# A change to a kernel

A Trainium2 kernel in Tile for eight cores. Each change is traced through the code before it is run; then its result is given, and at the end why.

## The inputs

From the reference program:

~~~python
kernel_name = 'mk_seq_preln_d1_jaxref_r8_2ee3ad'
_drawn_inputs = setup_float32
def setup_float32(seed: int=0):
    np.random.seed(seed)
    _w = jnp.asarray
    def _L0_attn_setup():
        import jax, jax.numpy as jnp
        import numpy as np
        HIDDEN = 256
        KEY = 256
        EPS = 1e-05
        key = jax.random.key(0)
        k1, k2, k3 = jax.random.split(key, 3)
        B, S = (4, 256)
        x = jax.random.normal(k1, (B, S, HIDDEN), dtype=jnp.float32)
        bq = 1.0 / np.sqrt(HIDDEN)
        qkv = jax.random.uniform(k2, (HIDDEN, KEY * 3), minval=-bq, maxval=bq, dtype=jnp.float32)
        bo = 1.0 / np.sqrt(KEY)
        o_proj = jax.random.uniform(k3, (KEY, HIDDEN), minval=-bo, maxval=bo, dtype=jnp.float32)
        gamma = jnp.ones((HIDDEN,), dtype=jnp.float32)
        beta = jnp.zeros((HIDDEN,), dtype=jnp.float32)
        return {'x': x, 'qkv': qkv, 'o_proj': o_proj, 'gamma': gamma, 'beta': beta}
    _L0_attn_in = _L0_attn_setup()
    def _L0_ffn_setup():
        import jax, jax.numpy as jnp
        import numpy as np
        HIDDEN = 256
        NUM_EXPERTS = 8
        TOP_K = 2
        MOE_INTER = 176
        SHARED_INTER = 704
        def _silu_and_mul(gu):
            i = gu.shape[-1] // 2
            return jax.nn.silu(gu[:, :i]) * gu[:, i:]
        key = jax.random.key(0)
        ks = jax.random.split(key, 7)
        s = 0.02
        return {'hidden_states': jax.random.normal(ks[0], (2, 256, HIDDEN), dtype=jnp.float32), 'gate_w': jax.random.normal(ks[1], (NUM_EXPERTS, HIDDEN), dtype=jnp.float32) * s, 'shared_gate_w': jax.random.normal(ks[2], (1, HIDDEN), dtype=jnp.float32) * s, 'shared_gate_up_w': jax.random.normal(ks[3], (2 * SHARED_INTER, HIDDEN), dtype=jnp.float32) * s, 'shared_down_w': jax.random.normal(ks[4], (HIDDEN, SHARED_INTER), dtype=jnp.float32) * s, 'w13': jax.random.normal(ks[5], (NUM_EXPERTS, 2 * MOE_INTER, HIDDEN), dtype=jnp.float32) * s, 'w2': jax.random.normal(ks[6], (NUM_EXPERTS, HIDDEN, MOE_INTER), dtype=jnp.float32) * s}
    _L0_ffn_in = _L0_ffn_setup()
    _d = {'L0_attn_x': _L0_attn_in['x'], 'L0_attn_qkv': _L0_attn_in['qkv'], 'L0_attn_o_proj': _L0_attn_in['o_proj'], 'L0_attn_gamma': _L0_attn_in['gamma'], 'L0_attn_beta': _L0_attn_in['beta'], 'L0_ffn_gate_w': _L0_ffn_in['gate_w'], 'L0_ffn_shared_gate_w': _L0_ffn_in['shared_gate_w'], 'L0_ffn_shared_gate_up_w': _L0_ffn_in['shared_gate_up_w'], 'L0_ffn_shared_down_w': _L0_ffn_in['shared_down_w'], 'L0_ffn_w13': _L0_ffn_in['w13'], 'L0_ffn_w2': _L0_ffn_in['w2']}
    _x0 = _d['L0_attn_x']
    _d['L0_attn_x'] = jax.random.normal(jax.random.fold_in(jax.random.key(0), 1), (4, 1024, 256), dtype=_x0.dtype)
    del _x0
    return _d
def setup_float32(seed=0):
    import zlib
    import numpy as np
    out = dict(_drawn_inputs(seed))
    spreads = {'L0_attn_gamma': (1.0, 0.6), 'L0_attn_beta': (0.0, 0.565)}
    factors = {'L0_attn_o_proj': 2.682,
     'L0_ffn_gate_w': 8.0,
     'L0_ffn_shared_gate_w': 8.0,
     'L0_ffn_shared_gate_up_w': 7.926,
     'L0_ffn_shared_down_w': 7.932,
     'L0_ffn_w13': 8.0,
     'L0_ffn_w2': 8.0}
    for name, (base, spread) in spreads.items():
        noise = np.random.default_rng([zlib.crc32(name.encode()), seed]).standard_normal(out[name].shape)
        drawn = base * np.exp(spread * noise) if base else spread * noise
        out[name] = jnp.asarray(drawn.astype(out[name].dtype))
    for name, factor in factors.items():
        out[name] = (out[name] * factor).astype(out[name].dtype)
    return out
def setup_inputs():
    return {k: jnp.asarray(v).astype(jnp.bfloat16) for k, v in setup_float32(0).items()}
~~~

## The kernel

This version passes the check below.

~~~python
import numpy as np
from contextlib import ExitStack
import concourse.bass as bass
from concourse import mybir
from concourse.masks import make_identity
from concourse.libnrt import PhysicalAddress, get_dma_mask_from_physical, logical_to_physical_core_id
F32 = mybir.dt.float32
BF16 = mybir.dt.bfloat16
ALU = mybir.AluOpType
ACTF = mybir.ActivationFunctionType
AX = mybir.AxisListType
NEG = -1.0e30
EPS = 1e-5
NCH = 17
C1 = 1.0 / np.sqrt(1.0 + EPS)
C2 = 1.0 / (1.0 + EPS)
def input_shard_spec():
    return {"L0_attn_x": (("core_a", "core_b"), None, None)}
class Plan:
    HOP = 190
    def __init__(self, nbanks):
        self.ops = []
        self.nbanks = nbanks
        self.lastw = {}
        self.readers = {}
    def op(self, engs, fn, r=(), w=(), banks=(), pri=0, keep=0, lat=0):
        i = len(self.ops)
        deps = set()
        r = list(r) + []
        for k in r:
            if k in self.lastw:
                deps.add(self.lastw[k])
        for k in w:
            if k in self.lastw:
                deps.add(self.lastw[k])
            deps.update(self.readers.get(k, ()))
        deps.discard(i)
        for k in w:
            self.lastw[k] = i
            self.readers[k] = []
        for k in r:
            self.readers.setdefault(k, []).append(i)
        self.ops.append(dict(engs=engs, fn=fn, deps=deps, banks=list(banks), pri=pri, keep=keep, lat=lat))
        return i
    def schedule(self):
        ops = self.ops
        n = len(ops)
        succ = [[] for _ in range(n)]
        for i, o in enumerate(ops):
            for d in o["deps"]:
                succ[d].append(i)
        cp = [0.0] * n
        for i in reversed(range(n)):
            c = min(ops[i]["engs"].values()) + ops[i]["lat"]
            cp[i] = c + max([cp[j] + self.HOP / 2 for j in succ[i]], default=0.0)
        users = {}
        for i, o in enumerate(ops):
            for b in o["banks"]:
                users.setdefault(b, set()).add(i)
        left = {b: len(u) for b, u in users.items()}
        bank_end = {}
        free_at = [0.0] * self.nbanks
        held = set()
        eng_free = {}
        fin = [None] * n
        eng_of = [None] * n
        nd = [len(o["deps"]) for o in ops]
        ready = [i for i in range(n) if nd[i] == 0]
        order = []
        while ready:
            best = None
            cands = []
            for i in ready:
                o = ops[i]
                new = [b for b in o["banks"] if b not in held]
                if new and len(free_at) - len(new) < o["keep"]:
                    continue
                tb = sorted(free_at)[len(new) - 1] if new else 0.0
                bo = None
                for e, c in o["engs"].items():
                    t = max(eng_free.get(e, 0.0), tb)
                    for d in o["deps"]:
                        t = max(t, fin[d] + (self.HOP if eng_of[d] != e else (0 if e == "P" else 60)))
                    if bo is None or t + c < bo[2]:
                        bo = (e, t, t + c)
                cands.append((i, bo))
            assert cands, "no bank free"
            tmin = min(b[1] for _, b in cands)
            i, (e, t, f) = max((x for x in cands if x[1][1] <= tmin + 1), key=lambda x: (ops[x[0]]["pri"] + cp[x[0]], -x[0]))
            o = ops[i]
            for b in o["banks"]:
                if b not in held:
                    held.add(b)
                    free_at.sort()
                    k = max(j for j, v in enumerate(free_at) if v <= t)
                    free_at.pop(k)
            eng_free[e] = f
            fin[i] = f + o["lat"]
            eng_of[i] = e
            order.append((t, i, e))
            for b in o["banks"]:
                left[b] -= 1
                bank_end[b] = max(bank_end.get(b, 0.0), f)
                if left[b] == 0:
                    free_at.append(bank_end[b] + self.HOP)
            ready.remove(i)
            for j in succ[i]:
                nd[j] -= 1
                if nd[j] == 0:
                    ready.append(j)
        assert len(order) == n
        order.sort(key=lambda x: (x[0], x[1]))
        self.makespan = max(fin)
        return order
def kernel(tc, ins, outs):
    nc = tc.nc
    out = outs[0]
    x = ins["L0_attn_x"]
    qkv = ins["L0_attn_qkv"]
    oproj = ins["L0_attn_o_proj"]
    gamma = ins["L0_attn_gamma"]
    beta = ins["L0_attn_beta"]
    gate_w = ins["L0_ffn_gate_w"]
    sgate_w = ins["L0_ffn_shared_gate_w"]
    sgu = ins["L0_ffn_shared_gate_up_w"]
    sdn = ins["L0_ffn_shared_down_w"]
    w13 = ins["L0_ffn_w13"]
    w2 = ins["L0_ffn_w2"]
    kk = np.arange(256)[None, None, :]
    qq = np.arange(128)[None, :, None]
    pp_ = np.arange(2)[:, None, None]
    mask_np = np.where(kk <= qq + 128 * pp_, 0.0, NEG).astype(np.float32)
    mask_dram = nc.inline_tensor(mask_np, name="mask_tab")
    w13g = nc.dram_tensor("w13g", [2, 8, 176, 256], BF16)
    V, S, G, T = nc.vector, nc.scalar, nc.gpsimd, nc.tensor
    with ExitStack() as es:
        const = es.enter_context(tc.sbuf_pool(name="const", bufs=1))
        psum = es.enter_context(tc.psum_pool(name="psum", bufs=8))
        def sb(name, shape, dt=BF16):
            return const.tile(shape, dt, name=name)
        def bank():
            return psum.tile([128, 512], F32, name="bank")
        def bankb():
            return psum.tile([128, 1024], BF16, name="bank")
        xs = sb("xs", [128, 8, 256])
        xv = x[0].rearrange("(b p) h -> p b h", p=128)
        wqkv = sb("wqkv", [128, 2, 768])
        wo = sb("wo", [128, 2, 256])
        gb = sb("gb", [128, 4])
        gwn = sb("gwn", [9, 256])
        maskt = sb("maskt", [128, 256])
        guS = sb("guS", [128, 2, 1408])
        guE = sb("guE", [128, 2, 2, 1408])
        dnS = sb("dnS", [128, 5, 256])
        dnT = sb("dnT", [128, 12, 256])
        sdnn = sb("sdnn", [128, 2, 64])
        w2n = sb("w2n", [128, 2, 8, 176])
        ident = sb("ident", [128, 128])
        tiny = sb("tiny", [128, 2], F32)
        nc.sync.dma_start(out=xs[:, 0:2, :], in_=xv[:, 0:2, :])
        nc.scalar.dma_start(out=xs[:, 2:4, :], in_=xv[:, 2:4, :])
        nc.sync.dma_start(out=xs[:, 4:6, :], in_=xv[:, 4:6, :])
        nc.scalar.dma_start(out=xs[:, 6:8, :], in_=xv[:, 6:8, :])
        nc.scalar.dma_start(out=wqkv[:], in_=qkv[:, :].rearrange("(c p) n -> p c n", p=128))
        nc.sync.dma_start(out=wo[:], in_=oproj[:, :].rearrange("(c p) n -> p c n", p=128))
        make_identity(nc, ident[:])
        neghalf = sb("neghalf", [128, 4], F32)
        nc.gpsimd.memset(neghalf[:], -0.5)
        pid_g = nc.gpsimd.partition_id()
        par_g = pid_g % 2
        nc.gpsimd.dma_start(out=gb[:, 0:2], in_=gamma[:].rearrange("(c p) -> p c", p=128))
        nc.gpsimd.dma_start(out=gb[:, 2:4], in_=beta[:].rearrange("(c p) -> p c", p=128))
        nc.gpsimd.dma_start(out=maskt[:], in_=mask_dram[bass.ds(par_g, 1), :, :].rearrange("o p k -> (o p) k"))
        nc.gpsimd.dma_start(out=gwn[0:8, :], in_=gate_w[:, :])
        nc.gpsimd.dma_start(out=gwn[8:9, :], in_=sgate_w[:, :])
        for g in range(2):
            nc.sync.dma_start(out=w13g[g].rearrange("e (a r) h -> a e (r h)", a=16),
                              in_=w13[:, 176 * g:176 * g + 176, :].rearrange("e (a r) h -> a e (r h)", a=16))
        for c in range(2):
            nc.sync.dma_start(out=w2n[:, c], in_=w2[:, 128 * c:128 * c + 128, :].rearrange("e p i -> p e i"))
        nc.sync.dma_start(out=sdnn[:], in_=sdn[:, 640:704].rearrange("(c p) i -> p c i", p=128))
        nc.sync.dma_start_transpose(out=guS[:, :, 0:704], in_=sgu[0:704, :])
        nc.sync.dma_start_transpose(out=guS[:, :, 704:1408], in_=sgu[704:1408, :])
        nc.sync.dma_start_transpose(out=dnS[:], in_=sdn[:, 0:640])
        for g in range(2):
            nc.sync.dma_start_transpose(out=guE[:, :, g, :], in_=w13g[g].rearrange("e r h -> (e r) h"))
        par_pe = nc.tensor.partition_id() % 2
        gbf = sb("gbf", [128, 4], F32)
        g16 = sb("g16", [128, 4], F32)
        gbc = sb("gbc", [128, 2], F32)
        wT = sb("wT", [128, 3, 2, 256])
        Ag = sb("Ag", [128, 2, 256])
        Bg = sb("Bg", [128, 2, 256])
        B0 = sb("B0", [128, 2, 256])
        bq = sb("bq", [128, 2])
        cvec = sb("cvec", [128, 2], F32)
        obias = sb("obias", [128, 256], F32)
        gwT = sb("gwT", [128, 2, 9])
        st = sb("st", [128, 8, 6], F32)
        mv = sb("mv", [128, 8, 2], F32)
        rr = sb("rr", [128, 8], F32)
        ve = sb("ve", [128, 8], F32)
        ve2 = sb("ve2", [128, 4], F32)
        zn = sb("zn", [128, 8, 256])
        zT = sb("zT", [128, 2, 1024])
        qT = sb("qT", [128, 2, 4, 128])
        own = sb("own", [128, 4, 4], F32)
        x1 = sb("x1", [128, 4, 256], F32)
        res = sb("res", [128, 4, 256], F32)
        nmax = sb("nmax", [128, 4, 3], F32)
        ssum = sb("ssum", [128, 4, 4], F32)
        Pm = sb("Pm", [128, 4, 1024])
        PT = sb("PT", [128, 4, 1024])
        oT = sb("oT", [128, 4, 256])
        st2 = sb("st2", [128, 4, 6], F32)
        mv2 = sb("mv2", [128, 4, 2], F32)
        rr2 = sb("rr2", [128, 4], F32)
        z2 = sb("z2", [128, 4, 256])
        z2T = sb("z2T", [128, 2, 512])
        top = sb("top", [128, 4, 8], F32)
        ls = sb("ls", [128, 4, 9], F32)
        th = sb("th", [128, 4, 9], F32)
        nd_ = sb("nd_", [128, 4, 2, 8], F32)
        er = sb("er", [128, 4, 8], F32)
        ex = sb("ex", [128, 4, 8], F32)
        dn = sb("dn", [128, 4, 2], F32)
        sel = sb("sel", [128, 4, 8], F32)
        wrep = sb("wrep", [128, 4, 8, 16])
        wsh = sb("wsh", [128, 4])
        wb = sb("wb", [128, 2, 512])
        slt = sb("slt", [128, 2, NCH, 256])
        h0 = sb("h0", [128, 2, NCH, 256])
        hh = sb("hh", [128, 2, NCH, 256])
        yo = sb("yo", [128, 4, 256])
        recv = sb("recv", [128, 8, 4, 256])
        zTv = zT[:].rearrange("p c (s t n) -> p c s t n", s=4, t=2)
        xsv = xs[:].rearrange("p (s t) n -> p s t n", t=2)
        mvv = mv[:].rearrange("p (s t) n -> p s t n", t=2)
        pl = Plan(8)
        bt = {}
        ENG = {"D": nc.vector, "A": nc.scalar, "G": nc.gpsimd}
        P_ = lambda cols: {"P": cols * 0.53 + 20}
        DA = lambda d, a: {"D": d, "A": a}
        def copy(eng, o, i):
            if eng == "A":
                nc.scalar.copy(o, i)
            else:
                ENG[eng].tensor_copy(o, i)
        def ext(key, t):
            pl.op({"X" + key: t}, lambda e: None, w=[key])
        ext("x0", 2700)
        ext("x1", 3300)
        ext("x2", 3500)
        ext("x3", 4000)
        ext("wqkv", 5000)
        ext("wo", 5300)
        ext("gb", 4500)
        ext("gw", 6500)
        ext("mask", 6000)
        ext("w2n", 13000)
        ext("guS", 15500)
        ext("guE", 21000)
        ext("ident", 800)
        ext("par", 2500)
        def mk(name, b16=False):
            if name not in bt:
                bt[name] = bankb() if b16 else bank()
            return bt[name]
        def w_transpose(t):
            b = "wt%d" % t
            def f(e):
                pb = mk(b, True)
                for kc in range(2):
                    for c in range(2):
                        T.transpose(pb[:, kc * 256 + c * 128: kc * 256 + c * 128 + 128],
                                    wqkv[:, c, t * 256 + kc * 128: t * 256 + kc * 128 + 128], ident[:])
            pl.op(P_(512), f, r=["wqkv", "ident"], w=[b], banks=[b])
            pl.op(DA(340, 480), lambda e: copy(e, wT[:, t], mk(b)[:, 0:512].rearrange("p (c n) -> p c n", c=2)),
                  r=[b], w=["wT%d" % t], banks=[b])
        def scaled(e, o, i, sc):
            if e == "A":
                S.activation(o, i, ACTF.Copy, scale=sc)
            else:
                V.tensor_scalar(o, i, sc, None, ALU.mult)
        def small_scales(e):
            S.copy(gbf[:], gb[:])
            S.mul(g16[:, 0:2], gb[:, 0:2], C2 / 16.0)
            S.mul(g16[:, 2:4], gb[:, 0:2], C1 / 16.0)
            S.mul(gbc[:], gb[:, 0:2], C1)
        pl.op({"A": 400}, small_scales, r=["gb"], w=["gbf"])
        w_transpose(0)
        w_transpose(1)
        def f_pa(e):
            pa = mk("pa")
            for c in range(2):
                for kc in range(2):
                    T.matmul(pa[:, 256 * c:256 * c + 256], lhsT=wT[:, 0, kc, 128 * c:128 * c + 128],
                             rhs=wT[:, 1, kc, :], start=(kc == 0), stop=(kc == 1))
        pl.op(P_(1024), f_pa, r=["wT0", "wT1"], w=["pa"], banks=["pa"])
        for c in range(2):
            pl.op(DA(331, 358), lambda e, c=c: scaled(e, Ag[:, c, :], mk("pa")[:, 256 * c:256 * c + 256], gbf[:, c:c + 1]),
                  r=["pa", "gbf"], w=["Ag%d" % c], banks=["pa"])
        def f_bq(e):
            for kc in range(2):
                for c in range(2):
                    T.matmul(mk("bv")[:, kc:kc + 1], lhsT=wqkv[:, c, 128 * kc:128 * kc + 128],
                             rhs=gb[:, 2 + c:3 + c], start=(c == 0), stop=(c == 1))
        pl.op(P_(200), f_bq, r=["wqkv", "gb"], w=["bv"], banks=["bv"])
        pl.op(DA(70, 100), lambda e: copy(e, bq[:], mk("bv")[:, 0:2]), r=["bv"], w=["bq"], banks=["bv"])
        def f_cv(e):
            for c in range(2):
                for kc in range(2):
                    T.matmul(mk("bv")[:, 2 + c:3 + c], lhsT=wT[:, 1, kc, 128 * c:128 * c + 128], rhs=bq[:, kc:kc + 1],
                             start=(kc == 0), stop=(kc == 1))
        pl.op(P_(200), f_cv, r=["wT1", "bq"], w=["bv"], banks=["bv"])
        pl.op({"D": 75}, lambda e: V.tensor_tensor(cvec[:], mk("bv")[:, 2:4], g16[:, 2:4], ALU.mult),
              r=["bv", "gbf"], w=["cvec"], banks=["bv"])
        for p in range(4):
            bs = (2 * p, 2 * p + 1)
            def f_st(e, bs=bs):
                for b in bs:
                    V.bn_stats(st[:, b, :], xs[:, b, :])
                for b in bs:
                    V.bn_aggr(mv[:, b, :], st[:, b, :])
            pl.op({"D": 900}, f_st, r=["x%d" % p], w=["mv%d" % p])
            def f_rr(e, p=p):
                G.tensor_scalar(ve[:, 2 * p:2 * p + 2], mv[:, 2 * p:2 * p + 2, 1], EPS * EPS * C2, None, ALU.add)
                G.tensor_tensor(rr[:, 2 * p:2 * p + 2], ve[:, 2 * p:2 * p + 2], neghalf[:, 0:2], ALU.pow)
            pl.op({"G": 850}, f_rr, r=["mv%d" % p, "ident"], w=["rr%d" % p])
            for b in bs:
                pl.op({"D": 256}, lambda e, b=b: V.tensor_scalar(zn[:, b, :], xs[:, b, :], mv[:, b, 0:1], rr[:, b:b + 1],
                                                                 ALU.subtract, ALU.mult),
                      r=["mv%d" % p, "rr%d" % p, "x%d" % p], w=["zn%d" % b])
            def f_zt(e, p=p, bs=bs):
                pb = mk("zt%d" % p, True)
                for b in bs:
                    for c in range(2):
                        o = c * 256 + (b % 2) * 128
                        T.transpose(pb[:, o:o + 128], zn[:, b, 128 * c:128 * c + 128], ident[:])
            pl.op(P_(512), f_zt, r=["zn%d" % b for b in bs] + ["ident"], w=["zt%d" % p], banks=["zt%d" % p])
            pl.op(DA(340, 480), lambda e, p=p: copy(e, zT[:, :, 256 * p:256 * p + 256],
                                                    mk("zt%d" % p)[:, 0:512].rearrange("p (c n) -> p c n", c=2)),
                  r=["zt%d" % p], w=["zT%d" % p], banks=["zt%d" % p])
        for hf in range(2):
            b = "pq%d" % hf
            def f_q(e, hf=hf, b=b):
                pq = mk(b)
                for c2 in range(2):
                    for c in range(2):
                        T.matmul(pq[:, 256 * c2:256 * c2 + 256], lhsT=Ag[:, c, 128 * c2:128 * c2 + 128],
                                 rhs=zTv[:, c, 2 * hf:2 * hf + 2, bass.ds(par_pe, 1), :].rearrange(
                                     "p s o n -> p s (o n)"), start=(c == 0), stop=(c == 1))
            pl.op(P_(1024), f_q, r=["Ag0", "Ag1", "zT%d" % (2 * hf), "zT%d" % (2 * hf + 1), "par"], w=[b], banks=[b])
            for c2 in range(2):
                def f_qe(e, hf=hf, c2=c2, b=b):
                    o = qT[:, c2, 2 * hf:2 * hf + 2, :]
                    i = mk(b)[:, 256 * c2:256 * c2 + 256].rearrange("p (s n) -> p s n", s=2)
                    if e == "A":
                        S.activation(o, i, ACTF.Identity, bias=cvec[:, c2:c2 + 1], scale=g16[:, c2:c2 + 1])
                    else:
                        V.tensor_scalar(o, i, g16[:, c2:c2 + 1], cvec[:, c2:c2 + 1], ALU.mult, ALU.add)
                pl.op(DA(331, 358), f_qe, r=[b, "cvec", "gbf"], w=["qT%d%d" % (hf, c2)], banks=[b])
        EXPS = []
        for s in range(4):
            nk = 256 * (s + 1)
            pieces = [(o, min(512, nk - o)) for o in range(0, nk, 512)]
            for i, (o, n) in enumerate(pieces):
                b = "s%d%d" % (s, i)
                last = i == len(pieces) - 1
                def f_s(e, s=s, o=o, n=n, b=b, last=last):
                    ps = mk(b)
                    for c in range(2):
                        T.matmul(ps[:, 0:n], lhsT=qT[:, c, s, :], rhs=zT[:, c, o:o + n],
                                 start=(c == 0), stop=(c == 1 and not last))
                    if last:
                        T.matmul(ps[:, n - 256:n], lhsT=ident[:], rhs=maskt[:], start=False, stop=True)
                pl.op(P_(2 * n + (256 if last else 0)), f_s,
                      r=["qT%d0" % (s // 2), "qT%d1" % (s // 2), "mask"] + ["zT%d" % j for j in range(o // 256, (o + n) // 256)],
                      w=[b], banks=[b])
                pl.op({"D": 65 + 1.04 * n}, lambda e, s=s, i=i, n=n, b=b: V.tensor_reduce(
                    nmax[:, s, i:i + 1], mk(b)[:, 0:n], AX.X, ALU.max, negate=True),
                      r=[b], w=["nm%d%d" % (s, i)], banks=[b])
            if len(pieces) == 2:
                pl.op({"D": 75}, lambda e, s=s: V.tensor_tensor(nmax[:, s, 2:3], nmax[:, s, 0:1], nmax[:, s, 1:2], ALU.min),
                      r=["nm%d0" % s, "nm%d1" % s], w=["nm%d" % s])
            nmi = 2 if len(pieces) == 2 else 0
            for i, (o, n) in enumerate(pieces):
                b = "s%d%d" % (s, i)
                pl.op({"A": 170 + 0.95 * n}, lambda e, s=s, i=i, o=o, n=n, b=b, nmi=nmi: S.activation(
                    Pm[:, s, o:o + n], mk(b)[:, 0:n], ACTF.Exp, bias=nmax[:, s, nmi:nmi + 1], scale=1.0,
                    accum_out=ssum[:, s, i:i + 1]),
                      r=[b, "nm%d" % s if nmi else "nm%d0" % s], w=["P%d%d" % (s, i)], banks=[b])
                EXPS.append("P%d%d" % (s, i))
            def f_rs(e, s=s, two=len(pieces) == 2):
                if two:
                    V.tensor_tensor(ssum[:, s, 2:3], ssum[:, s, 0:1], ssum[:, s, 1:2], ALU.add)
                    V.reciprocal(ssum[:, s, 3:4], ssum[:, s, 2:3])
                else:
                    V.reciprocal(ssum[:, s, 3:4], ssum[:, s, 0:1])
            pl.op({"D": 150}, f_rs, r=["P%d%d" % (s, i) for i in range(len(pieces))], w=["rs%d" % s], pri=-500)
        def f_own(e):
            G.tensor_copy(own[:, :, 0:2], mvv[:, :, bass.ds(par_g, 1), :].rearrange("p s o k -> p s (o k)"))
            G.tensor_scalar(own[:, :, 1], own[:, :, 1], EPS, None, ALU.add)
            G.tensor_tensor(own[:, :, 2], own[:, :, 1], neghalf[:], ALU.pow)
            G.tensor_tensor(own[:, :, 3], own[:, :, 0], own[:, :, 2], ALU.mult)
            G.tensor_scalar(own[:, :, 2], own[:, :, 2], 1.0, None, ALU.add)
        pl.op({"G": 1400}, f_own, r=["mv%d" % p for p in range(4)], w=["own"], pri=-1000)
        w_transpose(2)
        def f_pa2(e):
            pa2 = mk("pa2")
            for c in range(2):
                for kc in range(2):
                    T.matmul(pa2[:, 256 * c:256 * c + 256], lhsT=wT[:, 2, kc, 128 * c:128 * c + 128],
                             rhs=wo[:, kc, :], start=(kc == 0), stop=(kc == 1))
        pl.op(P_(1024), f_pa2, r=["wT2", "wo"], w=["pa2"], banks=["pa2"])
        pl.op(DA(620, 480), lambda e: copy(e, B0[:], mk("pa2")[:].rearrange("p (c n) -> p c n", c=2)),
              r=["pa2"], w=["B0"], banks=["pa2"])
        for c in range(2):
            pl.op(DA(331, 358), lambda e, c=c: scaled(e, Bg[:, c, :], mk("pa2")[:, 256 * c:256 * c + 256], gbc[:, c:c + 1]),
                  r=["pa2", "gbf"], w=["Bg%d" % c], banks=["pa2"])
        def f_pb(e):
            for c in range(2):
                T.matmul(mk("pbias")[:, 0:256], lhsT=gb[:, 2 + c:3 + c].to_broadcast([128, 128]), rhs=B0[:, c, :],
                         start=(c == 0), stop=(c == 1))
        pl.op(P_(512), f_pb, r=["B0", "gb"], w=["pbias"], banks=["pbias"])
        pl.op(DA(331, 264), lambda e: copy(e, obias[:], mk("pbias")[:, 0:256]), r=["pbias"], w=["obias"], banks=["pbias"])
        for s in range(4):
            def f_res(e, s=s):
                G.tensor_scalar(res[:, s, :], xsv[:, s, bass.ds(par_g, 1), :].rearrange("p o n -> p (o n)"),
                                own[:, s, 2:3], own[:, s, 3:4], ALU.mult, ALU.subtract)
            pl.op({"G": 620}, f_res, r=["own"], w=["res%d" % s], pri=-1000)
            pl.op({"G": 680}, lambda e, s=s: G.tensor_tensor(res[:, s, :], res[:, s, :], obias[:], ALU.add),
                  r=["obias"], w=["res%d" % s], pri=-1000)
        def f_gw(e):
            pb = mk("gwb", True)
            for c in range(2):
                T.transpose(pb[:, 16 * c:16 * c + 9], gwn[:, 128 * c:128 * c + 128], ident[0:9, 0:9])
        pl.op(P_(60), f_gw, r=["gw", "ident"], w=["gwb"], banks=["gwb"])
        pl.op(DA(75, 120), lambda e: copy(e, gwT[:], mk("gwb")[:, 0:32].rearrange("p (c n) -> p c n", c=2)[:, :, 0:9]),
              r=["gwb"], w=["gwT"], banks=["gwb"])
        for s in range(4):
            nb = 2 * (s + 1)
            np_ = 1 if s < 2 else 2
            def f_pt(e, s=s, nb=nb):
                pp = mk("pt%d" % s, True)
                for b in range(nb):
                    T.transpose(pp[:, 128 * b:128 * b + 128], Pm[:, s, 128 * b:128 * b + 128], ident[:])
            pl.op(P_(128 * nb), f_pt, r=["P%d%d" % (s, i) for i in range(np_)], w=["pt%d" % s], banks=["pt%d" % s])
            pl.op(DA(65 + 67 * nb, 50 + 107 * nb), lambda e, s=s, nb=nb: copy(e, PT[:, s, 0:128 * nb], mk("pt%d" % s)[:, 0:128 * nb]),
                  r=["pt%d" % s], w=["PT%d" % s], banks=["pt%d" % s])
            def f_pv(e, s=s, nb=nb):
                po = mk("po%d" % s)
                for c in range(2):
                    for b in range(nb):
                        T.matmul(po[:, 128 * c:128 * c + 128], lhsT=zn[:, b, 128 * c:128 * c + 128],
                                 rhs=PT[:, s, 128 * b:128 * b + 128], start=(b == 0), stop=(b == nb - 1))
            pl.op(P_(256 * nb), f_pv, r=["PT%d" % s], w=["po%d" % s], banks=["po%d" % s])
            pl.op(DA(331, 264), lambda e, s=s: copy(e, oT[:, s, :], mk("po%d" % s)[:, 0:256]), r=["po%d" % s],
                  w=["oT%d" % s], banks=["po%d" % s])
            def f_pj(e, s=s):
                for c in range(2):
                    T.matmul(mk("pj%d" % s)[:, 0:256], lhsT=oT[:, s, 128 * c:128 * c + 128], rhs=Bg[:, c, :],
                             start=(c == 0), stop=(c == 1))
            pl.op(P_(512), f_pj, r=["oT%d" % s, "Bg0", "Bg1"], w=["pj%d" % s], banks=["pj%d" % s])
            def f_x1(e, s=s):
                V.scalar_tensor_tensor(x1[:, s, :], mk("pj%d" % s)[:, 0:256], ssum[:, s, 3:4], res[:, s, :], ALU.mult, ALU.add)
            pl.op({"D": 400}, f_x1, r=["pj%d" % s, "rs%d" % s, "res%d" % s], w=["x1%d" % s], banks=["pj%d" % s])
            def f_s2(e, s=s):
                V.bn_stats(st2[:, s, :], x1[:, s, :])
                V.bn_aggr(mv2[:, s, :], st2[:, s, :])
            pl.op({"D": 520}, f_s2, r=["x1%d" % s], w=["mv2%d" % s])
            def f_rr2(e, s=s):
                G.tensor_scalar(ve2[:, s:s + 1], mv2[:, s, 1:2], EPS, None, ALU.add)
                G.tensor_tensor(rr2[:, s:s + 1], ve2[:, s:s + 1], neghalf[:, 0:1], ALU.pow)
            pl.op({"G": 700}, f_rr2, r=["mv2%d" % s], w=["rr2%d" % s])
            pl.op({"D": 330}, lambda e, s=s: V.tensor_scalar(z2[:, s, :], x1[:, s, :], mv2[:, s, 0:1], rr2[:, s:s + 1],
                                                             ALU.subtract, ALU.mult),
                  r=["x1%d" % s, "mv2%d" % s, "rr2%d" % s], w=["z2%d" % s])
            def f_z2t(e, s=s):
                for c in range(2):
                    T.transpose(mk("zb%d" % s, True)[:, 128 * c:128 * c + 128], z2[:, s, 128 * c:128 * c + 128], ident[:])
            pl.op(P_(256), f_z2t, r=["z2%d" % s], w=["zb%d" % s], banks=["zb%d" % s])
            pl.op(DA(200, 264), lambda e, s=s: copy(e, z2T[:, :, 128 * s:128 * s + 128],
                                                    mk("zb%d" % s)[:, 0:256].rearrange("p (c n) -> p c n", c=2)),
                  r=["zb%d" % s], w=["z2T%d" % s], banks=["zb%d" % s])
        pl.op({"A": 1500}, lambda e: S.activation(tiny[:, 1:2], gbf[:, 0:1], ACTF.Silu), r=EXPS + ["gbf"], w=["silu"])
        for s in range(4):
            b = "lg%d" % s
            def f_lg(e, s=s, b=b):
                for c in range(2):
                    T.matmul(mk(b)[:, 0:9], lhsT=z2T[:, c, 128 * s:128 * s + 128], rhs=gwT[:, c, :],
                             start=(c == 0), stop=(c == 1))
            pl.op(P_(60), f_lg, r=["z2T%d" % s, "gwT"], w=[b], banks=[b])
            def f_top(e, s=s, b=b):
                V.max(top[:, s, :], mk(b)[:, 0:8])
                V.tensor_scalar(ls[:, s, 0:8], mk(b)[:, 0:8], top[:, s, 0:1], None, ALU.subtract)
                V.tensor_copy(ls[:, s, 8:9], mk(b)[:, 8:9])
            pl.op({"D": 350}, f_top, r=[b], w=["ls%d" % s], banks=[b])
            pl.op({"A": 200}, lambda e, s=s: S.activation(th[:, s, :], ls[:, s, :], ACTF.Tanh, scale=0.5),
                  r=["ls%d" % s, "silu"], w=["th%d" % s])
            def f_r2(e, s=s, b=b):
                V.tensor_scalar(nd_[:, s, 0, :], th[:, s, 0:8], -1.0, 1.0, ALU.mult, ALU.add)
                V.reciprocal(er[:, s, :], nd_[:, s, 0, :])
                V.scalar_tensor_tensor(ex[:, s, :], th[:, s, 0:8], 1.0, er[:, s, :], ALU.add, ALU.mult)
                V.tensor_scalar(wsh[:, s:s + 1], th[:, s, 8:9], 0.5, 0.5, ALU.mult, ALU.add)
                V.tensor_reduce(dn[:, s, 0:1], ex[:, s, :], AX.X, ALU.add)
                V.reciprocal(dn[:, s, 1:2], dn[:, s, 0:1])
                V.tensor_scalar(sel[:, s, :], mk(b)[:, 0:8], top[:, s, 1:2], dn[:, s, 1:2], ALU.is_ge, ALU.mult)
                V.tensor_tensor(wrep[:, s], sel[:, s, :].unsqueeze(2).to_broadcast([128, 8, 16]),
                                ex[:, s, :].unsqueeze(2).to_broadcast([128, 8, 16]), ALU.mult)
            pl.op({"D": 1300}, f_r2, r=["th%d" % s, b], w=["wr%d" % s], banks=[b])
            def f_wb(e, s=s):
                pw = mk("pw%d" % s, True)
                T.transpose(pw[:, 0:128], wrep[:, s].rearrange("p e j -> p (e j)"), ident[:])
                T.transpose(pw[:, 128:256], wsh[:, s:s + 1].to_broadcast([128, 128]), ident[:])
            pl.op(P_(256), f_wb, r=["wr%d" % s], w=["pw%d" % s], banks=["pw%d" % s])
            pl.op(DA(200, 264), lambda e, s=s: copy(e, wb[:, :, 128 * s:128 * s + 128],
                                                    mk("pw%d" % s)[:, 0:256].rearrange("p (c n) -> p c n", c=2)),
                  r=["pw%d" % s], w=["wb%d" % s], banks=["pw%d" % s])
        for gi in range(3):
            chs = range(4 * gi, 4 * gi + 4)
            def f_dn(e, gi=gi, chs=chs):
                pb = mk("dn%d" % gi, True)
                for i, ch in enumerate(chs):
                    w = 64 if ch == 0 else 128
                    for c in range(2):
                        o = i * 256 + c * 128
                        ap = sdnn[:, c, :] if ch == 0 else w2n[:, c].rearrange("p e i -> p (e i)")[:, ch - 1:1408:11]
                        T.transpose(pb[0:w, o:o + 128], ap, ident[:])
            pl.op(P_(1024), f_dn, r=["w2n", "ident"], w=["dn%d" % gi], banks=["dn%d" % gi], pri=-2000, keep=3)
            def f_dne(e, gi=gi):
                pb = mk("dn%d" % gi)
                if gi == 0:
                    copy(e, dnT[0:64, 0, :], pb[0:64, 0:256])
                    copy(e, dnT[:, 1:4, :], pb[:, 256:1024].rearrange("p (k h) -> p k h", k=3))
                else:
                    copy(e, dnT[:, 4 * gi:4 * gi + 4, :], pb[:].rearrange("p (k h) -> p k h", k=4))
            pl.op(DA(640, 950), f_dne, r=["dn%d" % gi], w=["dnT%d" % gi], banks=["dn%d" % gi], pri=-2000)
        def gu_w(ch, g, c):
            if ch == 5:
                return guS[:, c, 704 * g + 640:704 * g + 704]
            if ch < 5:
                return guS[:, c, 704 * g + 128 * ch:704 * g + 128 * ch + 128]
            return guE[:, c, g, ch - 6:1408:11]
        for hf in range(2):
            t0 = 256 * hf
            fp = -3000 - 20000 * hf
            zk = ["z2T%d" % (2 * hf), "z2T%d" % (2 * hf + 1)]
            wk = ["wb%d" % (2 * hf), "wb%d" % (2 * hf + 1)]
            for ch in range(NCH):
                w = 64 if ch == 5 else 128
                b = "gu%d_%d" % (hf, ch)
                def f_gu(e, hf=hf, ch=ch, w=w, b=b, t0=t0):
                    pg = mk(b)
                    for g in range(2):
                        for c in range(2):
                            T.matmul(pg[0:w, 256 * g:256 * g + 256], lhsT=gu_w(ch, g, c),
                                     rhs=z2T[:, c, t0:t0 + 256], start=(c == 0), stop=(c == 1))
                pl.op(P_(1024), f_gu, r=zk + ["guS" if ch < 6 else "guE"], w=[b], banks=[b], pri=fp, keep=2)
                pl.op({"A": 270}, lambda e, hf=hf, ch=ch, w=w, b=b: S.activation(
                    slt[0:w, hf, ch, :], mk(b)[0:w, 0:256], ACTF.Silu), r=[b, "silu"], w=["sl" + b], banks=[b], pri=fp)
                pl.op({"D": 335}, lambda e, hf=hf, ch=ch, w=w, b=b: V.tensor_tensor(
                    h0[0:w, hf, ch, :], mk(b)[0:w, 256:512], slt[0:w, hf, ch, :], ALU.mult),
                    r=["sl" + b, b], w=["h0" + b], banks=[b], pri=fp)
                def f_hw(e, hf=hf, ch=ch, w=w, t0=t0):
                    ENG[e].tensor_tensor(hh[0:w, hf, ch, :], h0[0:w, hf, ch, :],
                                         wb[0:w, 1 if ch < 6 else 0, t0:t0 + 256], ALU.mult)
                pl.op({"G": 630, "D": 260}, f_hw, r=["h0" + b] + wk, w=["hh" + b], pri=fp)
                def f_dn2(e, hf=hf, ch=ch, w=w):
                    rhs = dnS[:, ch, :] if ch < 5 else dnT[0:w, ch - 5, :]
                    for t in range(2):
                        T.matmul(mk("acc%d%d" % (hf, t))[:, 0:256], lhsT=hh[0:w, hf, ch, 128 * t:128 * t + 128], rhs=rhs,
                                 start=(ch == 0), stop=(ch == NCH - 1))
                pl.op(P_(512), f_dn2, r=["hh" + b, "guS" if ch < 5 else "dnT%d" % ((ch - 5) // 4)],
                      w=["acc%d" % hf], banks=["acc%d0" % hf, "acc%d1" % hf], pri=fp + 500)
            for t in range(2):
                s = 2 * hf + t
                pl.op({"D": 335}, lambda e, hf=hf, t=t, s=s: V.tensor_tensor(
                    yo[:, s, :], mk("acc%d%d" % (hf, t))[:, 0:256], x1[:, s, :], ALU.add),
                    r=["acc%d" % hf], w=["yo%d" % s], banks=["acc%d%d" % (hf, t)])
        ov = out.rearrange("b (s t i) h -> s i b t h", s=4, t=2)
        def send_piece(cc, sem, s0, n):
            for arm in tc.SwitchCoreId([mybir.EngineType.Pool, mybir.EngineType.SP]):
                rank = arm.logical % 8
                par = arm.node_id_4 & 1
                me = arm.logical % 128
                root = logical_to_physical_core_id(me - rank, par, trn_type="TRN2")
                if rank == 0:
                    cc.wait_entry_barrier(synchronizes=[recv[:]])
                    cc.wait_inc(sem, 7 * 4, acquire=[recv[:]])
                    for s in range(s0, s0 + n):
                        nc.sync.dma_start(out=ov[s, :, 0, 0, :], in_=yo[:, s, :])
                        nc.sync.dma_start(out=ov[s, :, :, 1, :], in_=recv[:, 1:8:2, s, :])
                        nc.sync.dma_start(out=ov[s, :, 1:4, 0, :], in_=recv[:, 2:8:2, s, :])
                else:
                    mask_all = get_dma_mask_from_physical(arm.pa.phys, root)
                    engs = [e for e in range(16) if mask_all >> e & 1][:4]
                    pa = PhysicalAddress.from_phys(root)
                    cc.remote_dma(recv[:, rank, s0:s0 + n, :], yo[:, s0:s0 + n, :], remote_sem=sem, pid=pa.pnc,
                                  routing_id=pa.rid, dma_engine_mask=sum(1 << e for e in engs))
        with tc.collective(replica_groups=[list(range(8))], shared_outs=[recv[:]], sems=2) as cc:
            for hf in range(2):
                pl.op({"G": 300}, lambda e, hf=hf: send_piece(cc, cc.sems[hf], 2 * hf, 2),
                      r=["yo%d" % (2 * hf), "yo%d" % (2 * hf + 1)], w=["sent%d" % hf], lat=6000)
            order = pl.schedule()
            with tc.manual_schedule(engines={mybir.EngineType.PE, mybir.EngineType.Activation, mybir.EngineType.DVE,
                                             mybir.EngineType.Pool}):
                for t, i, e in order:
                    pl.ops[i]["fn"](e)
~~~

## The check

Each version is built for the chip and then run in the instruction-level simulator with its race detector on. The run must end, and the outputs must be finite and agree with the reference within bounds. A version can fail by a data race, a semaphore race, a deadlock, NaN or inf, wrong values, a read of memory that it has not written, or a refusal by the build. The simulator fills memory that was never written with NaN and refuses most reads of bytes that still belong to an earlier tile. Tile gives a tile its slot at its first write; tiles of one tag take their slots in the order in which the code first writes them, while other ready work may be reordered; a deadlock over slots is found when the kernel is built. The race detector takes semaphore waits and drains, with what follows from them, as order. Queue order serves between TensorE's matmuls and transposes, except in the row-tile case below; on another engine it does not order a compute instruction's write after an earlier compute instruction's read, whatever the distance. It also counts as data races, when nothing orders them, two engines on one PSUM bank and 32-partition quadrant, reads included; two matmuls from different row tiles of one tiling mode into one bank and quadrant; and two Pool instructions in which different Q7 cores both read or both write the same 16 partitions, the cores being counted from each operand's start partition. A wait on an engine's compute instruction covers its earlier compute instructions. Most reads of SBUF or PSUM bytes last written under another tensor's name are refused, padding included.

## Change 1, to the kernel above

~~~diff
--- before.py
+++ after.py
@@ -1,3 +1,4 @@
+import ml_dtypes
 import numpy as np
 from contextlib import ExitStack
 import concourse.bass as bass
@@ -22,8 +23,9 @@
         self.ops = []
         self.nbanks = nbanks
         self.lastw = {}
+        self.base = 50000
         self.readers = {}
-    def op(self, engs, fn, r=(), w=(), banks=(), pri=0, keep=0, lat=0):
+    def op(self, engs, fn, r=(), w=(), banks=(), pri=0, keep=0, lat=0, pre=False):
         i = len(self.ops)
         deps = set()
         r = list(r) + []
@@ -35,12 +37,13 @@
                 deps.add(self.lastw[k])
             deps.update(self.readers.get(k, ()))
         deps.discard(i)
+        pri += self.base
         for k in w:
             self.lastw[k] = i
             self.readers[k] = []
         for k in r:
             self.readers.setdefault(k, []).append(i)
-        self.ops.append(dict(engs=engs, fn=fn, deps=deps, banks=list(banks), pri=pri, keep=keep, lat=lat))
+        self.ops.append(dict(engs=engs, fn=fn, deps=deps, banks=list(banks), pri=pri, keep=keep, lat=lat, pre=pre))
         return i
     def schedule(self):
         ops = self.ops
@@ -129,9 +132,8 @@
     kk = np.arange(256)[None, None, :]
     qq = np.arange(128)[None, :, None]
     pp_ = np.arange(2)[:, None, None]
-    mask_np = np.where(kk <= qq + 128 * pp_, 0.0, NEG).astype(np.float32)
+    mask_np = np.where(kk <= qq + 128 * pp_, 0.0, NEG).astype(ml_dtypes.bfloat16)
     mask_dram = nc.inline_tensor(mask_np, name="mask_tab")
-    w13g = nc.dram_tensor("w13g", [2, 8, 176, 256], BF16)
     V, S, G, T = nc.vector, nc.scalar, nc.gpsimd, nc.tensor
     with ExitStack() as es:
         const = es.enter_context(tc.sbuf_pool(name="const", bufs=1))
@@ -157,33 +159,33 @@
         w2n = sb("w2n", [128, 2, 8, 176])
         ident = sb("ident", [128, 128])
         tiny = sb("tiny", [128, 2], F32)
+        make_identity(nc, ident[:])
+        neghalf = sb("neghalf", [128, 4], F32)
+        nc.gpsimd.memset(neghalf[:], -0.5)
         nc.sync.dma_start(out=xs[:, 0:2, :], in_=xv[:, 0:2, :])
         nc.scalar.dma_start(out=xs[:, 2:4, :], in_=xv[:, 2:4, :])
         nc.sync.dma_start(out=xs[:, 4:6, :], in_=xv[:, 4:6, :])
         nc.scalar.dma_start(out=xs[:, 6:8, :], in_=xv[:, 6:8, :])
         nc.scalar.dma_start(out=wqkv[:], in_=qkv[:, :].rearrange("(c p) n -> p c n", p=128))
         nc.sync.dma_start(out=wo[:], in_=oproj[:, :].rearrange("(c p) n -> p c n", p=128))
-        make_identity(nc, ident[:])
-        neghalf = sb("neghalf", [128, 4], F32)
-        nc.gpsimd.memset(neghalf[:], -0.5)
-        pid_g = nc.gpsimd.partition_id()
-        par_g = pid_g % 2
         nc.gpsimd.dma_start(out=gb[:, 0:2], in_=gamma[:].rearrange("(c p) -> p c", p=128))
         nc.gpsimd.dma_start(out=gb[:, 2:4], in_=beta[:].rearrange("(c p) -> p c", p=128))
-        nc.gpsimd.dma_start(out=maskt[:], in_=mask_dram[bass.ds(par_g, 1), :, :].rearrange("o p k -> (o p) k"))
         nc.gpsimd.dma_start(out=gwn[0:8, :], in_=gate_w[:, :])
         nc.gpsimd.dma_start(out=gwn[8:9, :], in_=sgate_w[:, :])
-        for g in range(2):
-            nc.sync.dma_start(out=w13g[g].rearrange("e (a r) h -> a e (r h)", a=16),
-                              in_=w13[:, 176 * g:176 * g + 176, :].rearrange("e (a r) h -> a e (r h)", a=16))
+        par_s = nc.sync.partition_id() % 2
+        nc.sync.dma_start(out=maskt[:], in_=mask_dram[bass.ds(par_s, 1), :, :].rearrange("o p k -> (o p) k"))
+        par_g = nc.gpsimd.partition_id() % 2
+        par_v = nc.vector.partition_id() % 2
+        par_a = nc.scalar.partition_id() % 2
         for c in range(2):
-            nc.sync.dma_start(out=w2n[:, c], in_=w2[:, 128 * c:128 * c + 128, :].rearrange("e p i -> p e i"))
-        nc.sync.dma_start(out=sdnn[:], in_=sdn[:, 640:704].rearrange("(c p) i -> p c i", p=128))
+            nc.scalar.dma_start(out=w2n[:, c], in_=w2[:, 128 * c:128 * c + 128, :].rearrange("e p i -> p e i"))
+        nc.scalar.dma_start(out=sdnn[:], in_=sdn[:, 640:704].rearrange("(c p) i -> p c i", p=128))
         nc.sync.dma_start_transpose(out=guS[:, :, 0:704], in_=sgu[0:704, :])
         nc.sync.dma_start_transpose(out=guS[:, :, 704:1408], in_=sgu[704:1408, :])
         nc.sync.dma_start_transpose(out=dnS[:], in_=sdn[:, 0:640])
-        for g in range(2):
-            nc.sync.dma_start_transpose(out=guE[:, :, g, :], in_=w13g[g].rearrange("e r h -> (e r) h"))
+        for e in range(8):
+            for g in range(2):
+                nc.sync.dma_start_transpose(out=guE[:, :, g, 176 * e:176 * e + 176], in_=w13[e, 176 * g:176 * g + 176, :])
         par_pe = nc.tensor.partition_id() % 2
         gbf = sb("gbf", [128, 4], F32)
         g16 = sb("g16", [128, 4], F32)
@@ -231,7 +233,6 @@
         slt = sb("slt", [128, 2, NCH, 256])
         h0 = sb("h0", [128, 2, NCH, 256])
         hh = sb("hh", [128, 2, NCH, 256])
-        yo = sb("yo", [128, 4, 256])
         recv = sb("recv", [128, 8, 4, 256])
         zTv = zT[:].rearrange("p c (s t n) -> p c s t n", s=4, t=2)
         xsv = xs[:].rearrange("p (s t) n -> p s t n", t=2)
@@ -248,18 +249,19 @@
                 ENG[eng].tensor_copy(o, i)
         def ext(key, t):
             pl.op({"X" + key: t}, lambda e: None, w=[key])
-        ext("x0", 2700)
-        ext("x1", 3300)
-        ext("x2", 3500)
-        ext("x3", 4000)
+        ext("x0", 2300)
+        ext("x1", 2600)
+        ext("x2", 3100)
+        ext("x3", 3400)
         ext("wqkv", 5000)
-        ext("wo", 5300)
-        ext("gb", 4500)
+        ext("wo", 5000)
+        ext("gb", 4800)
         ext("gw", 6500)
-        ext("mask", 6000)
-        ext("w2n", 13000)
-        ext("guS", 15500)
-        ext("guE", 21000)
+        ext("mask", 6500)
+        ext("w2n", 10500)
+        ext("guS", 10000)
+        ext("dnS", 11500)
+        ext("guE", 27500)
         ext("ident", 800)
         ext("par", 2500)
         def mk(name, b16=False):
@@ -402,9 +404,10 @@
             G.tensor_copy(own[:, :, 0:2], mvv[:, :, bass.ds(par_g, 1), :].rearrange("p s o k -> p s (o k)"))
             G.tensor_scalar(own[:, :, 1], own[:, :, 1], EPS, None, ALU.add)
             G.tensor_tensor(own[:, :, 2], own[:, :, 1], neghalf[:], ALU.pow)
+            G.tensor_scalar(own[:, :, 0], own[:, :, 0], -1.0, None, ALU.mult)
             G.tensor_tensor(own[:, :, 3], own[:, :, 0], own[:, :, 2], ALU.mult)
             G.tensor_scalar(own[:, :, 2], own[:, :, 2], 1.0, None, ALU.add)
-        pl.op({"G": 1400}, f_own, r=["mv%d" % p for p in range(4)], w=["own"], pri=-1000)
+        pl.op({"G": 2100}, f_own, r=["mv%d" % p for p in range(4)], w=["own"], pri=-1000)
         w_transpose(2)
         def f_pa2(e):
             pa2 = mk("pa2")
@@ -426,9 +429,13 @@
         pl.op(DA(331, 264), lambda e: copy(e, obias[:], mk("pbias")[:, 0:256]), r=["pbias"], w=["obias"], banks=["pbias"])
         for s in range(4):
             def f_res(e, s=s):
-                G.tensor_scalar(res[:, s, :], xsv[:, s, bass.ds(par_g, 1), :].rearrange("p o n -> p (o n)"),
-                                own[:, s, 2:3], own[:, s, 3:4], ALU.mult, ALU.subtract)
-            pl.op({"G": 620}, f_res, r=["own"], w=["res%d" % s], pri=-1000)
+                if e == "D":
+                    V.tensor_scalar(res[:, s, :], xsv[:, s, bass.ds(par_v, 1), :].rearrange("p o n -> p (o n)"),
+                                    own[:, s, 2:3], own[:, s, 3:4], ALU.mult, ALU.add)
+                else:
+                    S.activation(res[:, s, :], xsv[:, s, bass.ds(par_a, 1), :].rearrange("p o n -> p (o n)"),
+                                 ACTF.Identity, bias=own[:, s, 3:4], scale=own[:, s, 2:3])
+            pl.op(DA(330, 360), f_res, r=["own"], w=["res%d" % s], pri=-1000)
             pl.op({"G": 680}, lambda e, s=s: G.tensor_tensor(res[:, s, :], res[:, s, :], obias[:], ALU.add),
                   r=["obias"], w=["res%d" % s], pri=-1000)
         def f_gw(e):
@@ -472,7 +479,7 @@
             def f_rr2(e, s=s):
                 G.tensor_scalar(ve2[:, s:s + 1], mv2[:, s, 1:2], EPS, None, ALU.add)
                 G.tensor_tensor(rr2[:, s:s + 1], ve2[:, s:s + 1], neghalf[:, 0:1], ALU.pow)
-            pl.op({"G": 700}, f_rr2, r=["mv2%d" % s], w=["rr2%d" % s])
+            pl.op({"G": 700}, f_rr2, r=["mv2%d" % s], w=["rr2%d" % s], pre=True)
             pl.op({"D": 330}, lambda e, s=s: V.tensor_scalar(z2[:, s, :], x1[:, s, :], mv2[:, s, 0:1], rr2[:, s:s + 1],
                                                              ALU.subtract, ALU.mult),
                   r=["x1%d" % s, "mv2%d" % s, "rr2%d" % s], w=["z2%d" % s])
@@ -517,6 +524,7 @@
             pl.op(DA(200, 264), lambda e, s=s: copy(e, wb[:, :, 128 * s:128 * s + 128],
                                                     mk("pw%d" % s)[:, 0:256].rearrange("p (c n) -> p c n", c=2)),
                   r=["pw%d" % s], w=["wb%d" % s], banks=["pw%d" % s])
+        pl.base = 0
         for gi in range(3):
             chs = range(4 * gi, 4 * gi + 4)
             def f_dn(e, gi=gi, chs=chs):
@@ -566,18 +574,18 @@
                     ENG[e].tensor_tensor(hh[0:w, hf, ch, :], h0[0:w, hf, ch, :],
                                          wb[0:w, 1 if ch < 6 else 0, t0:t0 + 256], ALU.mult)
                 pl.op({"G": 630, "D": 260}, f_hw, r=["h0" + b] + wk, w=["hh" + b], pri=fp)
-                def f_dn2(e, hf=hf, ch=ch, w=w):
-                    rhs = dnS[:, ch, :] if ch < 5 else dnT[0:w, ch - 5, :]
-                    for t in range(2):
+                for t in range(2):
+                    def f_dn2(e, hf=hf, ch=ch, w=w, t=t):
+                        rhs = dnS[:, ch, :] if ch < 5 else dnT[0:w, ch - 5, :]
                         T.matmul(mk("acc%d%d" % (hf, t))[:, 0:256], lhsT=hh[0:w, hf, ch, 128 * t:128 * t + 128], rhs=rhs,
                                  start=(ch == 0), stop=(ch == NCH - 1))
-                pl.op(P_(512), f_dn2, r=["hh" + b, "guS" if ch < 5 else "dnT%d" % ((ch - 5) // 4)],
-                      w=["acc%d" % hf], banks=["acc%d0" % hf, "acc%d1" % hf], pri=fp + 500)
+                    pl.op(P_(236), f_dn2, r=["hh" + b, "dnS" if ch < 5 else "dnT%d" % ((ch - 5) // 4)],
+                          w=["acc%d%d" % (hf, t)], banks=["acc%d%d" % (hf, t)], pri=fp + 500 - 9000 * (hf * t))
             for t in range(2):
                 s = 2 * hf + t
                 pl.op({"D": 335}, lambda e, hf=hf, t=t, s=s: V.tensor_tensor(
-                    yo[:, s, :], mk("acc%d%d" % (hf, t))[:, 0:256], x1[:, s, :], ALU.add),
-                    r=["acc%d" % hf], w=["yo%d" % s], banks=["acc%d%d" % (hf, t)])
+                    recv[:, 0, s, :], mk("acc%d%d" % (hf, t))[:, 0:256], x1[:, s, :], ALU.add),
+                    r=["acc%d%d" % (hf, t)], w=["yo%d" % s], banks=["acc%d%d" % (hf, t)])
         ov = out.rearrange("b (s t i) h -> s i b t h", s=4, t=2)
         def send_piece(cc, sem, s0, n):
             for arm in tc.SwitchCoreId([mybir.EngineType.Pool, mybir.EngineType.SP]):
@@ -587,23 +595,28 @@
                 root = logical_to_physical_core_id(me - rank, par, trn_type="TRN2")
                 if rank == 0:
                     cc.wait_entry_barrier(synchronizes=[recv[:]])
-                    cc.wait_inc(sem, 7 * 4, acquire=[recv[:]])
+                    cc.wait_inc(sem, 7 * 8, acquire=[recv[:]])
                     for s in range(s0, s0 + n):
-                        nc.sync.dma_start(out=ov[s, :, 0, 0, :], in_=yo[:, s, :])
-                        nc.sync.dma_start(out=ov[s, :, :, 1, :], in_=recv[:, 1:8:2, s, :])
-                        nc.sync.dma_start(out=ov[s, :, 1:4, 0, :], in_=recv[:, 2:8:2, s, :])
+                        for t in range(2):
+                            nc.sync.dma_start(out=ov[s, :, :, t, :], in_=recv[:, t:8:2, s, :])
                 else:
                     mask_all = get_dma_mask_from_physical(arm.pa.phys, root)
-                    engs = [e for e in range(16) if mask_all >> e & 1][:4]
+                    engs = [e for e in range(16) if mask_all >> e & 1][:8]
                     pa = PhysicalAddress.from_phys(root)
-                    cc.remote_dma(recv[:, rank, s0:s0 + n, :], yo[:, s0:s0 + n, :], remote_sem=sem, pid=pa.pnc,
+                    cc.remote_dma(recv[:, rank, s0:s0 + n, :], recv[:, 0, s0:s0 + n, :], remote_sem=sem, pid=pa.pnc,
                                   routing_id=pa.rid, dma_engine_mask=sum(1 << e for e in engs))
-        with tc.collective(replica_groups=[list(range(8))], shared_outs=[recv[:]], sems=2) as cc:
-            for hf in range(2):
-                pl.op({"G": 300}, lambda e, hf=hf: send_piece(cc, cc.sems[hf], 2 * hf, 2),
-                      r=["yo%d" % (2 * hf), "yo%d" % (2 * hf + 1)], w=["sent%d" % hf], lat=6000)
-            order = pl.schedule()
-            with tc.manual_schedule(engines={mybir.EngineType.PE, mybir.EngineType.Activation, mybir.EngineType.DVE,
-                                             mybir.EngineType.Pool}):
-                for t, i, e in order:
+        ccs = []
+        for s in range(4):
+            pl.op({"G": 300}, lambda e, s=s: send_piece(ccs[0], ccs[0].sems[s], s, 1),
+                  r=["yo%d" % s], w=["sent"], lat=6000)
+        order = pl.schedule()
+        last = max(k for k, (t, i, e) in enumerate(order) if pl.ops[i]["pre"])
+        engs = {mybir.EngineType.PE, mybir.EngineType.Activation, mybir.EngineType.DVE, mybir.EngineType.Pool}
+        with tc.manual_schedule(engines=engs):
+            for t, i, e in order[:last + 1]:
+                pl.ops[i]["fn"](e)
+        with tc.collective(replica_groups=[list(range(8))], shared_outs=[recv[:]], sems=4) as cc:
+            ccs.append(cc)
+            with tc.manual_schedule(engines=engs):
+                for t, i, e in order[last + 1:]:
                     pl.ops[i]["fn"](e)
~~~

### Trace

1. The hunks in order.
- `import ml_dtypes`; `Plan.base = 50000` is added to `pri`; a `pre` flag is stored on each op.
- The mask table becomes bf16, and the DRAM tensor `w13g` goes.
- `make_identity` and `neghalf` move up. The mask load moves to the sync queue with `par_s`; `par_v` and `par_a` are new. `w2n` and `sdnn` loads move to the scalar queue.
- `guE` is filled by 16 transposes straight from `w13`.
- `yo` goes; `recv[:, 0]` takes its place.
- `ext` times change, and key `dnS` is added.
- `f_own` gains a negation; `f_res` moves from Pool to DVE or ACT.
- `rr2` ops get `pre=True`; `pl.base = 0` is set before the FFN ops.
- `f_dn2` is split per `t`, so the keys become `acc00` to `acc11`.
- Sends become four pieces with four semaphores, a count of 56 and eight engines; output DMAs become two per piece.
- The schedule is cut in two, and the collective opens at the cut.

2. Mask. `maskt` is bf16 and the table was fp32, so the old load cast and had to be on the Pool queue. The table is now bf16, so the sync load casts nothing. The Trainium skill's DMA page allows a cast only from GpSimd, and that limit is no longer touched. -1e30 is finite in bf16. `par_s` comes from the SP engine that issues the DMA. It closes.

3. The transposes. For e=0, g=0 the source is `w13[0, 0:176, :]`, [176, 256], and the destination is `guE[:, :, 0, 0:176]`, [128, 2, 176]. For e=3, g=1 the rows are 176:352 and the columns 528:704. For e=7 the columns are 1232:1408, which ends exactly at the width. Does alignment hold? The DMA page asks for a multiple of 16 rows, a 2-byte dtype and 32-byte alignment: 176 = 11·16, 176·2 = 352 = 11·32 bytes, and the g step is 2816 = 88·32 bytes. Column 176e + r holds what the `(e r)` flattening gave, so `guE[:, c, g, ch - 6:1408:11]` reads the same weights. All transposes are on one sync stream, so the two-stream corruption does not arise.

4. Removing `w13g` removes its DRAM write and the wait on it. The sources are now kernel inputs, so nothing needs that order. `w2n` and `sdnn` keep their shapes, and their readers `f_dn` are ordered by Tile.

5. `f_own` and `f_res`. Column 0 becomes -mean, column 3 becomes -mean·r, column 2 becomes 1+r. Then `res = x*(1+r) + (-mean*r)`, which equals the old `mult, subtract` with +mean·r. Is column 3 formed from the right r? The product is taken before the `+1.0` line, as before. The ACT form is Identity with fp32 [128,1] scale and bias, the same expression. Operands are SBUF and legal on both engines; `par_v` and `par_a` belong to the engines that use them. The Pool add of `obias` now follows a DVE or ACT write; Tile sees the access to `res` and makes the semaphore. The Plan keeps the order through the key `res%d`. All Pool operands start at partition 0, so no Q7 core crosses into another's partitions.

6. `f_dn2`. For hf=0 the chain on `acc00` has start at ch=0 and stop at ch=16; the write key chains ch 0, 1, ..., 8, ..., 16 in order. `acc00` and `acc01` are separate [128, 512] fp32 banks, so one `start` cannot clear the other's bits. Right factor: ch<5 uses `dnS`, ch=5 uses `dnT[0:64, 0]`, ch=16 uses `dnT[:, 11]`, key `dnT2`. These agree with the read keys.

7. Could the planner or the slots stall with more split accumulators? At most four acc banks are live, leaving four; `gu` with keep=2 needs three free, and can have two live. Its bank is released by ACT and DVE work that takes no bank. `dn` with keep=3 needs four free and gets them when `gu` drains. An acc op needs one bank rather than two. The emitted order is sorted by start time, and a bank is retaken only at or after its modelled end, so never more than eight are live. This closes.

8. The cut. `last` is the final `rr2` op. A send emitted before it would hit `ccs[0]` on an empty list. The earliest send needs `yo0`, hence ch=16, hence `guE` at 27500 in the model; `rr2` of s=3 needs only attention, raised by 50000. The model's attention input times end near 6500, so all `rr2` ops come well before 27500. The `recv` writes also fall after the cut, inside the collective.

9. `recv` as the local buffer. DVE writes `recv[:, 0, s, :]` in bf16, as `yo` was. On ranks 1 to 7 the remote DMA reads `recv[:, 0, s0:s0+1, :]` and lands at `recv[:, rank, ...]` on the root. Can a peer overwrite slot 0 of the root? Rank is 1 to 7, so no. The root reads for t=0 slots 0,2,4,6 and for t=1 slots 1,3,5,7, into `ov[s, :, :, t, :]`, [128, 4, 256]. Slot 2b+t is batch b, parity t, the same map as the three old DMAs. Slot 0 is written locally by DVE, the other seven by peers; none is unwritten, and the name stays `recv`.

10. Waits. Per piece: seven senders, eight engines each, 56; `wait_inc(sem, 7 * 8, ...)` matches if the mask has eight engines. Pieces 0 to 3 use sems 0 to 3, so no increment of one piece can meet another's wait. Does the mask have eight set bits? `get_dma_mask_from_physical` is not printed; a short mask would hang the root, but the lines do not show one.

11. Could `acquire=[recv[:]]` close a cycle? On the root, the DVE write of `recv[:, 0, 1]` may be made to wait for piece 0's `wait_inc`, which needs only peers' piece 0. Peers wait on the root only for entry. The key `sent` fixes piece order 0,1,2,3 on every core. No cycle. The DVE write reaches the SP output DMA through Tile's tracking of `recv`; the overlap with the acquire adds order rather than removing it.

12. Weighing. Values, banks, keys and counts agree. The riskiest access is the root's output read of `recv[:, t:8:2, s, :]`, closed by the DVE dependency and by `wait_inc(sem, 7 * 8, acquire=[recv[:]])`. The remaining doubt is the number of engines in the mask and the collective's treatment of a locally written shared buffer. The forecast is a pass.

Verdict before the run: it passes the check (chance of passing: 77 in 100).

### Result

The version passed the check.

## Why change 1 passed

A near version was refused by the build:

~~~text
ValueError: only gpsimd can initiate dmas that cast (dtypes that differ, or float32r to float32r), but attempted to cast in_=AP(tensor=DRamTensorHandle(name='mask_tab', shape=VecI64([2, 128, 256]), dtype=dt.float32, base_partition=0, manual_sbuf_range=None, manual_base_name=None, donated_from=None), offset=RuntimeValue(val=BinaryOp(left=RuntimeValue(val=BinaryOp(left=RuntimeValue(val=RegisterHandle(name="SP_tmp_partition_id_130", engine=SP), min_val=0, max_val=7, guaranteed_mod_val=0, out_of_modulus=1), right=RuntimeValue(val=2, min_val=2, max_val=2, guaranteed_mod_val=0, out_of_modulus=2), op=python_mod), min_val=0, max_val=1, guaranteed_mod_val=0, out_of_modulus=1), right=RuntimeValue(val= [cut]
~~~

From that version to this one:

~~~diff
--- before.py
+++ after.py
@@ -1,2 +1,3 @@
+import ml_dtypes
 import numpy as np
 from contextlib import ExitStack
@@ -23,4 +24,5 @@
         self.nbanks = nbanks
         self.lastw = {}
+        self.base = 50000
         self.readers = {}
     def op(self, engs, fn, r=(), w=(), banks=(), pri=0, keep=0, lat=0, pre=False):
@@ -36,4 +38,5 @@
             deps.update(self.readers.get(k, ()))
         deps.discard(i)
+        pri += self.base
         for k in w:
             self.lastw[k] = i
@@ -130,5 +133,5 @@
     qq = np.arange(128)[None, :, None]
     pp_ = np.arange(2)[:, None, None]
-    mask_np = np.where(kk <= qq + 128 * pp_, 0.0, NEG).astype(np.float32)
+    mask_np = np.where(kk <= qq + 128 * pp_, 0.0, NEG).astype(ml_dtypes.bfloat16)
     mask_dram = nc.inline_tensor(mask_np, name="mask_tab")
     V, S, G, T = nc.vector, nc.scalar, nc.gpsimd, nc.tensor
@@ -522,4 +525,5 @@
                                                     mk("pw%d" % s)[:, 0:256].rearrange("p (c n) -> p c n", c=2)),
                   r=["pw%d" % s], w=["wb%d" % s], banks=["pw%d" % s])
+        pl.base = 0
         for gi in range(3):
             chs = range(4 * gi, 4 * gi + 4)
~~~

The easiest place to break was the mask load. The change moves it off the Pool queue: `nc.sync.dma_start(out=maskt[:], in_=mask_dram[bass.ds(par_s, 1), :, :]...)`, while `maskt = sb("maskt", [128, 256])` is bf16 by the default of `sb`. What keeps it legal is `.astype(ml_dtypes.bfloat16)` on `mask_np`: source and destination then share a dtype and the DMA is a plain copy.

The near version kept `.astype(np.float32)`. Its build stopped with "only gpsimd can initiate dmas that cast", naming `mask_tab` as `dt.float32` with an SP register in the offset. The deciding rule stands in the message, and the Trainium skill's page on DMA bandwidth and descriptors says the same: a cast during DMA needs GpSimd. The kernel before the change also had an fp32 table, but its load was `nc.gpsimd.dma_start`, so the cast was allowed.

The near version also lacked the `base` priority lines; the message does not concern them, and what they alone do is not run.

The other large risk, `recv[:, 0]` as local output and send source, is closed because peers write only slots 1 to 7 and the root's reads of `recv` wait for `wait_inc(sem, 7 * 8, acquire=[recv[:]])`.

On a chip. No chip run of this version is shown, and a pass in the simulator leaves that open.

The trace in hindsight. Step 2 decided it: bf16 table, so the sync load casts nothing.

Step 7 is right at "leaving four; `gu` with keep=2 needs three free". The scheduler skips an op when `len(free_at) - len(new) < o["keep"]`, so three free suffices; with four accumulators held, four banks are free, two `gu` ops leave two, and a third is skipped. 

Step 8 rests partly on modelled times rather than a traced schedule, and step 10 on the unprinted `get_dma_mask_from_physical`. The pass settles both for the simulated run: no send preceded the collective and the count of 56 was met. Step 11's doubt about a `wait_inc` cycle is settled too: by default that call executes nothing and holds back this core's later accesses to the acquired buffer, but piece 0's count needs only the peers' piece 0, and the run ended.

To carry over. When a DMA moves from the GpSimd queue to another engine's queue, compare the source tensor's dtype with the destination tile's, since only GpSimd may issue a DMA that casts.
